# A change to a kernel

A Trainium2 kernel in Tile for eight cores. Each change is traced through the code before it is run; then its result is given, and at the end why.

## The reference

~~~python
import numpy as np
import jax
import jax.numpy as jnp
def _softmax(x, axis=-1):
    return jax.nn.softmax(x, axis=axis)
def _gelu(x):
    return jax.nn.gelu(x, approximate=True)
def _silu(x):
    return jax.nn.silu(x)
def _sigmoid(x):
    return jax.nn.sigmoid(x)
def _layernorm(x, axis=-1, eps=1e-05):
    m = jnp.mean(x, axis=axis, keepdims=True)
    v = jnp.var(x, axis=axis, keepdims=True)
    return (x - m) / jnp.sqrt(v + eps)
def _scatter_add(tgt, idx, src, axis=0):
    return tgt.at[idx].add(src)
def _segment_sum(src, seg, n):
    return jax.ops.segment_sum(src, seg, n)
kernel_name = 'mk_adj_resnorm_d2_adj_r2_271b53'
def setup_float32(seed: int=0):
    np.random.seed(seed)
    _w = jnp.asarray
    def _rec_inputs():
        import jax
        import jax.numpy as jnp
        _gk = jax.random.key(0)
        x = -0.0005207 + 1.001 * jax.random.normal(jax.random.fold_in(_gk, 1), (8, 1024, 128), jnp.float32)
        _w = (1.0 + jnp.arange(1024, dtype=jnp.float32)) ** (-0.5)
        _w = _w / _w.mean()
        _pij = jnp.clip(0.00195312 * _w[:, None] * _w[None, :], 0.0, 1.0)
        _a = jax.random.uniform(jax.random.fold_in(_gk, 2), (1024, 1024)) < _pij
        _a = jnp.logical_or(_a, jnp.swapaxes(_a, -1, -2))
        _af = _a.astype(jnp.float32)
        adj = _af
        return (x, adj)
    x, adj = _rec_inputs()
    def _L0_gnn_setup():
        import jax, jax.numpy as jnp
        import numpy as np
        B, N, F_IN, F_OUT = (8, 1024, 128, 128)
        ALPHA = 0.1
        NEG_BIG = -9000000000000000.0
        def _pair_indices(n):
            m = jnp.arange(n)[:, None] * n + jnp.arange(n)[None, :]
            nn = n * n
            k1, k2 = (2 * m, 2 * m + 1)
            idx1 = jnp.where(k1 < nn, k1 // n, k1 % n)
            idx2 = jnp.where(k2 < nn, k2 // n, k2 % n)
            return (idx1, idx2)
        key = jax.random.key(0)
        k1, k2, k3, k4 = jax.random.split(key, 4)
        x = jax.random.normal(k1, (B, N, F_IN), dtype=jnp.float32)
        adj = jnp.ones((N, N), dtype=jnp.float32) - jnp.eye(N, dtype=jnp.float32)
        others_weight = jax.random.normal(k2, (F_IN, F_OUT), dtype=jnp.float32) * (1.0 / np.sqrt(F_OUT))
        self_weight = jax.random.normal(k3, (F_IN, F_OUT), dtype=jnp.float32) * (1.0 / np.sqrt(F_OUT))
        att_weight = jax.random.normal(k4, (2 * F_OUT, 1), dtype=jnp.float32)
        return {'x': x, 'adj': adj, 'others_weight': others_weight, 'self_weight': self_weight, 'att_weight': att_weight}
    _L0_gnn_all = _L0_gnn_setup()
    _L0_gnn_in = {k: v for k, v in _L0_gnn_all.items() if k in ('others_weight', 'self_weight', 'att_weight')}
    del _L0_gnn_all
    def _L1_gnn_setup():
        import jax, jax.numpy as jnp
        import numpy as np
        B, N, D = (32, 512, 128)
        TIME_STEP = 5
        key = jax.random.key(0)
        ks = jax.random.split(key, 12)
        s2 = 1.0 / np.sqrt(2 * D)
        s1 = 1.0 / np.sqrt(D)
        return {'input': jax.random.normal(ks[0], (B, N, D), jnp.float32), 'in_matrix': jax.random.uniform(ks[1], (N, N), jnp.float32), 'out_matrix': jax.random.uniform(ks[2], (N, N), jnp.float32), 'w3_w': jax.random.normal(ks[3], (D, 2 * D), jnp.float32) * s2, 'w3_b': jnp.zeros((D,), jnp.float32), 'u3_w': jax.random.normal(ks[4], (D, D), jnp.float32) * s1, 'u3_b': jnp.zeros((D,), jnp.float32), 'w4_w': jax.random.normal(ks[5], (D, 2 * D), jnp.float32) * s2, 'w4_b': jnp.zeros((D,), jnp.float32), 'w5_w': jax.random.normal(ks[6], (D, 2 * D), jnp.float32) * s2, 'w5_b': jnp.zeros((D,), jnp.float32), 'u5_w': jax.random.normal(ks[7], (D, D), jnp.float32) * s1, 'u5_b': jnp.zeros((D,), jnp.float32), 'time_step': TIME_STEP}
    _L1_gnn_all = _L1_gnn_setup()
    _L1_gnn_in = {k: v for k, v in _L1_gnn_all.items() if k in ('w3_w', 'w3_b', 'u3_w', 'u3_b', 'w4_w', 'w4_b', 'w5_w', 'w5_b', 'u5_w', 'u5_b')}
    del _L1_gnn_all
    return {'x': x, 'adj': adj, 'L0_gnn_others_weight': _L0_gnn_in['others_weight'], 'L0_gnn_self_weight': _L0_gnn_in['self_weight'], 'L0_gnn_att_weight': _L0_gnn_in['att_weight'], 'L1_gnn_w3_w': _L1_gnn_in['w3_w'], 'L1_gnn_w3_b': _L1_gnn_in['w3_b'], 'L1_gnn_u3_w': _L1_gnn_in['u3_w'], 'L1_gnn_u3_b': _L1_gnn_in['u3_b'], 'L1_gnn_w4_w': _L1_gnn_in['w4_w'], 'L1_gnn_w4_b': _L1_gnn_in['w4_b'], 'L1_gnn_w5_w': _L1_gnn_in['w5_w'], 'L1_gnn_w5_b': _L1_gnn_in['w5_b'], 'L1_gnn_u5_w': _L1_gnn_in['u5_w'], 'L1_gnn_u5_b': _L1_gnn_in['u5_b']}
def reference_float32(x, adj, L0_gnn_others_weight, L0_gnn_self_weight, L0_gnn_att_weight, L1_gnn_w3_w, L1_gnn_w3_b, L1_gnn_u3_w, L1_gnn_u3_b, L1_gnn_w4_w, L1_gnn_w4_b, L1_gnn_w5_w, L1_gnn_w5_b, L1_gnn_u5_w, L1_gnn_u5_b):
    import jax
    import jax.numpy as jnp
    def _L0_gnn_ref(x, adj, others_weight, self_weight, att_weight):
        import jax, jax.numpy as jnp
        import numpy as np
        B, N, F_IN, F_OUT = (8, 1024, 128, 128)
        ALPHA = 0.1
        NEG_BIG = -9000000000000000.0
        def _pair_indices(n):
            m = jnp.arange(n)[:, None] * n + jnp.arange(n)[None, :]
            nn = n * n
            k1, k2 = (2 * m, 2 * m + 1)
            idx1 = jnp.where(k1 < nn, k1 // n, k1 % n)
            idx2 = jnp.where(k2 < nn, k2 // n, k2 % n)
            return (idx1, idx2)
        b, n, _ = x.shape
        f_out = others_weight.shape[1]
        h = x @ others_weight
        a1 = att_weight[:f_out, 0]
        a2 = att_weight[f_out:, 0]
        u1 = h @ a1
        u2 = h @ a2
        idx1, idx2 = _pair_indices(n)
        e = u1[:, idx1] + u2[:, idx2]
        e = jnp.where(e >= 0, e, ALPHA * e)
        att = jnp.where(adj > 0, e, NEG_BIG)
        att = jax.nn.softmax(att, axis=1)
        out = jnp.einsum('bik,bkl->bil', att, h)
        out = out + x @ self_weight
        return out
    def _L1_gnn_ref(input, in_matrix, out_matrix, w3_w, w3_b, u3_w, u3_b, w4_w, w4_b, w5_w, w5_b, u5_w, u5_b, time_step):
        import jax, jax.numpy as jnp
        import numpy as np
        B, N, D = (32, 512, 128)
        TIME_STEP = 5
        def step(h, _):
            m_in = jnp.einsum('nm,bmd->bnd', in_matrix, h)
            m_out = jnp.einsum('nm,bmd->bnd', out_matrix, h)
            av = jnp.concatenate([m_in, m_out], axis=-1)
            u3 = h @ u3_w.T + u3_b
            z = jax.nn.sigmoid(av @ w3_w.T + w3_b + u3)
            r = jax.nn.sigmoid(av @ w4_w.T + w4_b + u3)
            hv = jnp.tanh(av @ w5_w.T + w5_b + (r * h @ u5_w.T + u5_b))
            h = (1.0 - z) * h + z * hv
            return (h, None)
        h, _ = jax.lax.scan(step, input, None, length=time_step)
        return h
    x = _layernorm(x + _L0_gnn_ref(x, adj, L0_gnn_others_weight, L0_gnn_self_weight, L0_gnn_att_weight), axis=-1)
    x = _layernorm(x + _L1_gnn_ref(x, adj, adj, L1_gnn_w3_w, L1_gnn_w3_b, L1_gnn_u3_w, L1_gnn_u3_b, L1_gnn_w4_w, L1_gnn_w4_b, L1_gnn_w5_w, L1_gnn_w5_b, L1_gnn_u5_w, L1_gnn_u5_b, 5), axis=-1)
    return x
_drawn_inputs = setup_float32
def setup_float32(seed=0):
    import zlib
    import numpy as np
    out = dict(_drawn_inputs(seed))
    spreads = {'L1_gnn_w3_b': (0.0, 0.1),
     'L1_gnn_u3_b': (0.0, 0.1),
     'L1_gnn_w4_b': (0.0, 0.8),
     'L1_gnn_w5_b': (0.0, 0.1),
     'L1_gnn_u5_b': (0.0, 0.1)}
    factors = {}
    for name, (base, spread) in spreads.items():
        noise = np.random.default_rng([zlib.crc32(name.encode()), seed]).standard_normal(out[name].shape)
        drawn = base * np.exp(spread * noise) if base else spread * noise
        out[name] = jnp.asarray(drawn.astype(out[name].dtype))
    for name, factor in factors.items():
        out[name] = (out[name] * factor).astype(out[name].dtype)
    return out
def setup_inputs():
    return {k: jnp.asarray(v).astype(jnp.bfloat16) for k, v in setup_float32(0).items()}
def reference(**inputs):
    out = reference_float32(**{k: v.astype(jnp.float32) for k, v in inputs.items()})
    return jax.tree.map(lambda v: v.astype(jnp.bfloat16), out)
~~~

## The kernel

This version passes the check below.

~~~python
import concourse.tile as tile
import concourse.bass as bass
from concourse import mybir
from concourse.masks import make_identity
from concourse.kernels.custom_comms.mesh import tile_mesh_allgather_device
AF = mybir.ActivationFunctionType
OP = mybir.AluOpType
BF = mybir.dt.bfloat16
F32 = mybir.dt.float32
NEG = -9007199254740992.0
EPS = 1e-5
STEPS = 5
def input_shard_spec():
    return {"x": (("core_a", "core_b", "hbm"), None, None)}
def kernel(tc, ins, outs):
    nc = tc.nc
    out = outs[0]
    V, S, G, T = nc.vector, nc.scalar, nc.gpsimd, nc.tensor
    with tc.sbuf_pool(name="sb", bufs=1) as sb, tc.sbuf_pool(name="wk", bufs=2) as wk:
        x_nat = sb.tile([128, 8, 128], BF, name="x_nat")
        nc.sync.dma_start(out=x_nat[:], in_=ins["x"][0].rearrange("(p t) d -> p t d", t=8))
        adj_nat = sb.tile([128, 8, 1024], BF, name="adj_nat")
        adj_v = ins["adj"].rearrange("(p t) c -> p t c", t=8)
        wo = sb.tile([128, 128], BF, name="wo")
        ws = sb.tile([128, 128], BF, name="ws")
        rows = sb.tile([1, 7 * 128], BF, name="rows")
        nc.scalar.dma_start(out=wo[:], in_=ins["L0_gnn_others_weight"][:, :])
        nc.scalar.dma_start(out=rows[:, 0:256], in_=ins["L0_gnn_att_weight"].rearrange("a b -> b a"))
        for q in range(4):
            nc.sync.dma_start(out=adj_nat[:, 2 * q : 2 * q + 2, :], in_=adj_v[:, 2 * q : 2 * q + 2, :])
        nc.scalar.dma_start(out=ws[:], in_=ins["L0_gnn_self_weight"][:, :])
        wl1 = sb.tile([128, 8, 128], BF, name="wl1")
        for i, n in enumerate(["w3", "w4", "w5"]):
            nc.scalar.dma_start(
                out=wl1[:, 2 * i : 2 * i + 2, :], in_=ins[f"L1_gnn_{n}_w"].rearrange("a (c d) -> a c d", c=2)
            )
        nc.scalar.dma_start(out=wl1[:, 6, :], in_=ins["L1_gnn_u3_w"][:, :])
        nc.scalar.dma_start(out=wl1[:, 7, :], in_=ins["L1_gnn_u5_w"][:, :])
        for i, n in enumerate(["w3", "u3", "w4", "w5", "u5"]):
            nc.scalar.dma_start(out=rows[:, 256 + 128 * i : 384 + 128 * i], in_=ins[f"L1_gnn_{n}_b"].rearrange("(o a) -> o a", o=1))
        ident = sb.tile([128, 128], BF, name="ident")
        make_identity(nc, ident[:])
        one = sb.tile([1, 1], BF, name="one")
        V.memset(one[:], 1.0)
        mhalf = sb.tile([128, 4], F32, name="mhalf")
        V.memset(mhalf[:], -0.5)
        adjT = sb.tile([128, 8, 8, 128], BF, name="adjT")
        xT = sb.tile([128, 1024], BF, name="xT")
        h_sb = sb.tile([128, 8, 128], BF, name="h_sb")
        h0 = sb.tile([128, 8, 128], BF, name="h0")
        hT0 = sb.tile([128, 1024], BF, name="hT0")
        bias = sb.tile([128, 3], F32, name="bias")
        wT = sb.tile([128, 5, 128], BF, name="wT")
        with tc.psum_pool(name="psw", bufs=1) as psw, tc.psum_pool(name="psa", bufs=2) as psa, tc.psum_pool(
            name="psy", bufs=1
        ) as psy:
            pw = psw.tile([128, 128], BF, name="pw", tag="w")
            T.transpose(pw[:], wo[:], ident[:])
            woT = sb.tile([128, 128], BF, name="woT")
            V.tensor_copy(woT[:], pw[:])
            pa = psw.tile([128, 16], F32, name="pa", tag="w2")
            for c in range(2):
                T.matmul(pa[:, c : c + 1], rows[:, 128 * c : 128 * c + 128], one[:], start=True, stop=True)
            for c, (a, b) in enumerate([(0, 1), (2, 1), (3, 4)]):
                T.matmul(pa[:, 2 + c : 3 + c], rows[:, 256 + 128 * a : 384 + 128 * a], one[:], start=True, stop=False)
                T.matmul(pa[:, 2 + c : 3 + c], rows[:, 256 + 128 * b : 384 + 128 * b], one[:], start=False, stop=True)
            a12 = sb.tile([128, 2], BF, name="a12")
            V.tensor_copy(a12[:], pa[:, 0:2])
            V.tensor_copy(bias[:], pa[:, 2:5])
            pv = psw.tile([128, 2], F32, name="pv", tag="w")
            T.matmul(pv[:], woT[:], a12[:], start=True, stop=True)
            v12 = sb.tile([128, 2], BF, name="v12")
            V.tensor_copy(v12[:], pv[:])
            vs = sb.tile([128, 1], F32, name="vs")
            V.tensor_reduce(vs[:], pv[:], axis=mybir.AxisListType.X, op=OP.add)
            vrep = sb.tile([128, 64], BF, name="vrep")
            V.tensor_copy(vrep[:], vs[:, 0:1].to_broadcast([128, 64]))
            px = psa.tile([128, 1024], BF, name="px", tag="tr")
            for t in range(8):
                T.transpose(px[:, t * 128 : t * 128 + 128], x_nat[:, t, :], ident[:])
            V.tensor_copy(xT[:], px[:])
            for hf in range(2):
                ph = psa.tile([128, 4, 128], F32, name="ph", tag="tr")
                for t in range(4):
                    tt = 4 * hf + t
                    T.matmul(ph[:, t, :], xT[:, tt * 128 : tt * 128 + 128], wo[:], start=True, stop=True)
                S.copy(h_sb[:, 4 * hf : 4 * hf + 4, :], ph[:])
            xv = xT[:].rearrange("d (tm tb q e) -> d tm tb q e", tm=4, tb=2, e=2)
            pF = psw.tile([128, 2, 4, 64], F32, name="pF", tag="w")
            for b in range(2):
                for th in range(2):
                    T.matmul(pF[64 * b : 64 * b + 64, th, :, :], vrep[:], xv[:, :, b, :, th], start=True, stop=True)
            F = sb.tile([128, 8, 64], F32, name="F")
            F1 = sb.tile([128, 8, 64], F32, name="F1")
            pFv = pF[:].rearrange("p a b c -> p (a b) c")
            S.mul(F1[:], pFv, 0.1)
            V.tensor_tensor(F[:], pFv, F1[:], OP.max)
            pg = psw.tile([128, 8], F32, name="pg", tag="w2")
            for t in range(8):
                for hf in range(2):
                    o = pg[64 * hf : 64 * hf + 64, t : t + 1]
                    T.matmul(o, xv[:, t % 4, 0, :, t // 4], v12[:, 0:1], start=True, stop=False)
                    T.matmul(o, xv[:, t % 4, 1, :, t // 4], v12[:, 1:2], start=False, stop=True)
            g = sb.tile([128, 8], F32, name="g")
            g1 = sb.tile([128, 8], F32, name="g1")
            S.mul(g1[:], pg[:], 0.1)
            V.tensor_tensor(g[:], pg[:], g1[:], OP.max)
            for s in range(8):
                pt = psa.tile([128, 8, 128], BF, name="pt", tag="tr")
                av = adj_nat[:, s, :].rearrange("p (q t) -> p t q", t=8)
                for t in range(8):
                    T.transpose(pt[:, t, :], av[:, t, :], ident[:])
                if s % 2:
                    V.tensor_copy(adjT[:, :, s, :], pt[:])
                else:
                    S.copy(adjT[:, :, s, :], pt[:])
            for i in range(5):
                pw = psw.tile([128, 128], F32, name="pw2", tag="w")
                if i < 3:
                    T.matmul(pw[:], wl1[:, 2 * i, :], ident[:], start=True, stop=False)
                    T.matmul(pw[:], wl1[:, 2 * i + 1, :], ident[:], start=False, stop=True)
                else:
                    T.matmul(pw[:], wl1[:, 3 + i, :], ident[:], start=True, stop=True)
                S.copy(wT[:, i, :], pw[:])
            B = sb.tile([128, 8, 8, 64], BF, name="B")
            mk = sb.tile([128, 8, 8, 64], BF, name="mk")
            cnt = sb.tile([128, 8], F32, name="cnt")
            for t in range(8):
                V.tensor_scalar(B[:, t], adjT[:, t, :, 0:64], 0.0, NEG, OP.is_le, OP.mult)
                V.tensor_scalar(
                    mk[:, t], adjT[:, t, :, 64:128], 0.0, 0.0, OP.is_gt, OP.add, accum_out=cnt[:, t : t + 1]
                )
            M0 = sb.tile([128, 8], F32, name="M0")
            t2 = sb.tile([128, 8], F32, name="t2")
            V.scalar_tensor_tensor(M0[:], cnt[:], 0.0, g[:], OP.is_gt, OP.mult)
            V.tensor_scalar(t2[:], cnt[:], 0.0, NEG, OP.is_le, OP.mult)
            V.tensor_tensor(M0[:], M0[:], t2[:], OP.add)
            M = sb.tile([128, 8], F32, name="M")
            nM = sb.tile([128, 8], F32, name="nM")
            w = sb.tile([128, 8], F32, name="w")
            wn = sb.tile([128, 8], F32, name="wn")
            Zt = sb.tile([128, 8], F32, name="Zt")
            Z = sb.tile([128, 8], F32, name="Z")
            E = sb.tile([128, 8, 8, 128], BF, name="E")
            hs = sb.tile([128, 8, 128], BF, name="hs")
            y = [psy.tile([128, 4, 128], F32, name=f"y{i}") for i in range(2)]
            for i in range(2):
                T.matmul(y[i][:], ident[:], x_nat[:, 4 * i : 4 * i + 4, :], start=True, stop=False)
                for t in range(4):
                    tt = 4 * i + t
                    T.matmul(y[i][:, t, :], xT[:, tt * 128 : tt * 128 + 128], ws[:], start=False, stop=False)
            for t in range(8):
                c = slice(t, t + 1)
                L = wk.tile([128, 8, 64], F32, name="L")
                V.tensor_tensor_reduce(L[:], B[:, t], F[:], 1.0, M0[:, c], OP.add, OP.max, M[:, c])
                V.tensor_scalar(nM[:, c], M[:, c], -1.0, None, OP.mult)
                S.activation(E[:, t, :, 0:64], L[:], AF.Exp, bias=nM[:, c], accum_out=Zt[:, c])
                S.activation(w[:, c], M0[:, c], AF.Exp, bias=nM[:, c])
                V.tensor_scalar(wn[:, c], M[:, c], NEG, None, OP.is_le)
                V.tensor_scalar(E[:, t, :, 64:128], mk[:, t], w[:, c], wn[:, c], OP.mult, OP.add)
                V.scalar_tensor_tensor(Z[:, c], cnt[:, c], w[:, c], Zt[:, c], OP.mult, OP.add)
                V.scalar_tensor_tensor(Z[:, c], wn[:, c], 512.0, Z[:, c], OP.mult, OP.add)
                V.reciprocal(Z[:, c], Z[:, c])
                V.tensor_scalar(hs[:, t, :], h_sb[:, t, :], Z[:, c], None, OP.mult)
                for tp in range(8):
                    T.matmul(y[tp // 4][:, tp % 4, :], E[:, t, tp, :], hs[:, t, :], start=False, stop=(t == 7 and tp % 4 == 3))
            def layernorm(ys, hf, dst, name):
                st = wk.tile([128, 4, 6], F32, name="st" + name, tag="st")
                mv = wk.tile([128, 4, 2], F32, name="mv" + name, tag="mv")
                rs = wk.tile([128, 4], F32, name="rs" + name, tag="rs")
                for t in range(4):
                    V.bn_stats(st[:, t, :], ys[:, t, :])
                    V.bn_aggr(mv[:, t, :], st[:, t, :])
                V.tensor_scalar(rs[:], mv[:, :, 1], EPS, None, OP.add)
                G.tensor_tensor(rs[:], rs[:], mhalf[:], OP.pow)
                for t in range(4):
                    V.tensor_scalar(
                        dst[:, 4 * hf + t, :], ys[:, t, :], mv[:, t, 0:1], rs[:, t : t + 1], OP.subtract, OP.mult
                    )
            for hf in range(2):
                layernorm(y[hf], hf, h0, f"a{hf}")
                ptr = psa.tile([128, 512], BF, name="ptr", tag="tr")
                for t in range(4):
                    T.transpose(ptr[:, t * 128 : t * 128 + 128], h0[:, 4 * hf + t, :], ident[:])
                S.copy(hT0[:, 512 * hf : 512 * hf + 512], ptr[:])
        with tc.psum_pool(name="pm", bufs=2) as pm, tc.psum_pool(name="pg", bufs=2) as pg:
            hT, hn = hT0, h0
            for step in range(STEPS):
                m_sb = wk.tile([128, 1024], BF, name="m_sb")
                r_sb = wk.tile([128, 1024], BF, name="r_sb")
                z_sb = wk.tile([128, 1024], BF, name="z_sb")
                v_sb = wk.tile([128, 1024], BF, name="v_sb")
                rh = wk.tile([128, 1024], BF, name="rh")
                zh = wk.tile([128, 1024], BF, name="zh")
                hT2 = wk.tile([128, 1024], BF, name="hT2")
                hn2 = wk.tile([128, 8, 128], BF, name="hn2")
                mp = []
                for hf in range(2):
                    sl = slice(512 * hf, 512 * hf + 512)
                    mm = pm.tile([128, 512], F32, name="mm", tag="m")
                    for t in range(8):
                        T.matmul(mm[:], hn[:, t, :], adjT[:, t, 4 * hf : 4 * hf + 4, :], start=t == 0, stop=t == 7)
                    V.tensor_copy(m_sb[:, sl], mm[:])
                for hf in range(2):
                    sl = slice(512 * hf, 512 * hf + 512)
                    pr = pg.tile([128, 512], F32, name="pr", tag="r")
                    T.matmul(pr[:], wT[:, 3, :], hT[:, sl], start=True, stop=False)
                    T.matmul(pr[:], wT[:, 1, :], m_sb[:, sl], start=False, stop=True)
                    S.activation(r_sb[:, sl], pr[:], AF.Sigmoid, bias=bias[:, 1:2])
                    pz = pg.tile([128, 512], F32, name="pz", tag="z")
                    T.matmul(pz[:], wT[:, 3, :], hT[:, sl], start=True, stop=False)
                    T.matmul(pz[:], wT[:, 0, :], m_sb[:, sl], start=False, stop=True)
                    S.activation(z_sb[:, sl], pz[:], AF.Sigmoid, bias=bias[:, 0:1])
                    V.tensor_tensor(rh[:, sl], r_sb[:, sl], hT[:, sl], OP.mult)
                    hv = pm.tile([128, 512], F32, name="hv", tag="m")
                    T.matmul(hv[:], wT[:, 2, :], m_sb[:, sl], start=True, stop=False)
                    T.matmul(hv[:], wT[:, 4, :], rh[:, sl], start=False, stop=True)
                    S.activation(v_sb[:, sl], hv[:], AF.Tanh, bias=bias[:, 2:3])
                    V.tensor_tensor(zh[:, sl], z_sb[:, sl], hT[:, sl], OP.mult)
                    V.tensor_tensor(zh[:, sl], hT[:, sl], zh[:, sl], OP.subtract)
                    V.tensor_tensor(hT2[:, sl], z_sb[:, sl], v_sb[:, sl], OP.mult)
                    V.tensor_tensor(hT2[:, sl], hT2[:, sl], zh[:, sl], OP.add)
                    if step < STEPS - 1:
                        ptr = pg.tile([128, 512], BF, name="ptr2", tag="t")
                        for t in range(4):
                            tt = 4 * hf + t
                            T.transpose(ptr[:, t * 128 : t * 128 + 128], hT2[:, tt * 128 : tt * 128 + 128], ident[:])
                        S.copy(hn2[:, 4 * hf : 4 * hf + 4, :], ptr[:].rearrange("p (a b) -> p a b", a=4))
                    else:
                        py = pg.tile([128, 4, 128], F32, name="py", tag="t")
                        T.matmul(py[:], ident[:], h0[:, 4 * hf : 4 * hf + 4, :], start=True, stop=False)
                        for t in range(4):
                            tt = 4 * hf + t
                            T.matmul(py[:, t, :], hT2[:, tt * 128 : tt * 128 + 128], ident[:], start=False, stop=t == 3)
                        layernorm(py, hf, hn2, f"b{hf}")
                hT, hn = hT2, hn2
        every = sb.tile([128, 8, 1024], BF, name="every")
        with tc.collective(replica_groups=[list(range(8))], shared_outs=[every[:]], sems=1) as cc:
            (recv,) = cc.sems
            inc = cc.remote_dma_broadcast_einops(
                every[:], hn[:].rearrange("p a b -> p (a b)"), remote_sem=recv, repeat="R p f -> S p R f"
            )
            cc.wait_inc(recv, inc, acquire=[every[:]])
        nc.sync.dma_start(
            out=out.rearrange("b (p t) d -> p b (t d)", t=8), in_=every[:]
        )
~~~

## The check

Each version is built for the chip and then run in the instruction-level simulator with its race detector on. The run must end, and the outputs must be finite and agree with the reference within bounds. A version can fail by a data race, a semaphore race, a deadlock, NaN or inf, wrong values, a read of memory that it has not written, or a refusal by the build. The simulator fills memory that was never written with NaN and refuses most reads of bytes that still belong to an earlier tile. Tile gives a tile its slot at its first write; tiles of one tag take their slots in the order in which the code first writes them, while other ready work may be reordered; a deadlock over slots is found when the kernel is built.

## Change 1, to the kernel above

~~~diff
--- before.py
+++ after.py
@@ -17,168 +17,157 @@
     out = outs[0]
     V, S, G, T = nc.vector, nc.scalar, nc.gpsimd, nc.tensor
     with tc.sbuf_pool(name="sb", bufs=1) as sb, tc.sbuf_pool(name="wk", bufs=2) as wk:
-        x_nat = sb.tile([128, 8, 128], BF, name="x_nat")
-        nc.sync.dma_start(out=x_nat[:], in_=ins["x"][0].rearrange("(p t) d -> p t d", t=8))
-        adj_nat = sb.tile([128, 8, 1024], BF, name="adj_nat")
-        adj_v = ins["adj"].rearrange("(p t) c -> p t c", t=8)
+        xT = sb.tile([128, 1024], BF, name="xT")
+        adjT = sb.tile([128, 8, 1024], BF, name="adjT")
         wo = sb.tile([128, 128], BF, name="wo")
         ws = sb.tile([128, 128], BF, name="ws")
-        rows = sb.tile([1, 7 * 128], BF, name="rows")
+        arep = sb.tile([128, 2, 128], BF, name="arep")
+        rows = sb.tile([1, 5 * 128], BF, name="rows")
+        wraw = sb.tile([128, 8, 128], BF, name="wraw")
+        wT = sb.tile([128, 5, 128], BF, name="wT")
+        adj = ins["adj"]
+        X = nc.sync.dma_start_transpose
+        X(out=xT[:], in_=ins["x"][0])
         nc.scalar.dma_start(out=wo[:], in_=ins["L0_gnn_others_weight"][:, :])
-        nc.scalar.dma_start(out=rows[:, 0:256], in_=ins["L0_gnn_att_weight"].rearrange("a b -> b a"))
-        for q in range(4):
-            nc.sync.dma_start(out=adj_nat[:, 2 * q : 2 * q + 2, :], in_=adj_v[:, 2 * q : 2 * q + 2, :])
+        nc.scalar.dma_start(
+            out=arep[:], in_=ins["L0_gnn_att_weight"].rearrange("(o c p) b -> o c (p b)", o=1, c=2).to_broadcast([128, 2, 128])
+        )
+        for lo, hi in [(0, 1), (1, 2), (2, 4), (4, 6), (6, 8)]:
+            X(out=adjT[:, lo:hi, :], in_=adj[:, 128 * lo : 128 * hi])
         nc.scalar.dma_start(out=ws[:], in_=ins["L0_gnn_self_weight"][:, :])
-        wl1 = sb.tile([128, 8, 128], BF, name="wl1")
         for i, n in enumerate(["w3", "w4", "w5"]):
-            nc.scalar.dma_start(
-                out=wl1[:, 2 * i : 2 * i + 2, :], in_=ins[f"L1_gnn_{n}_w"].rearrange("a (c d) -> a c d", c=2)
-            )
-        nc.scalar.dma_start(out=wl1[:, 6, :], in_=ins["L1_gnn_u3_w"][:, :])
-        nc.scalar.dma_start(out=wl1[:, 7, :], in_=ins["L1_gnn_u5_w"][:, :])
+            X(out=wraw[:, 2 * i : 2 * i + 2, :], in_=ins[f"L1_gnn_{n}_w"][:, :])
+        X(out=wT[:, 3, :], in_=ins["L1_gnn_u3_w"][:, :])
+        X(out=wT[:, 4, :], in_=ins["L1_gnn_u5_w"][:, :])
         for i, n in enumerate(["w3", "u3", "w4", "w5", "u5"]):
-            nc.scalar.dma_start(out=rows[:, 256 + 128 * i : 384 + 128 * i], in_=ins[f"L1_gnn_{n}_b"].rearrange("(o a) -> o a", o=1))
+            nc.sync.dma_start(out=rows[:, 128 * i : 128 * i + 128], in_=ins[f"L1_gnn_{n}_b"].rearrange("(o a) -> o a", o=1))
         ident = sb.tile([128, 128], BF, name="ident")
         make_identity(nc, ident[:])
         one = sb.tile([1, 1], BF, name="one")
         V.memset(one[:], 1.0)
+        epsb = sb.tile([128, 1], F32, name="epsb")
+        V.memset(epsb[:], EPS)
         mhalf = sb.tile([128, 4], F32, name="mhalf")
         V.memset(mhalf[:], -0.5)
-        adjT = sb.tile([128, 8, 8, 128], BF, name="adjT")
-        xT = sb.tile([128, 1024], BF, name="xT")
+        warm = sb.tile([128, 512], BF, name="warm")
+        V.memset(warm[:], 0.0)
+        lnj = sb.tile([128, 1], F32, name="lnj")
+        S.activation(lnj[:], epsb[:], AF.Ln)
         h_sb = sb.tile([128, 8, 128], BF, name="h_sb")
         h0 = sb.tile([128, 8, 128], BF, name="h0")
         hT0 = sb.tile([128, 1024], BF, name="hT0")
         bias = sb.tile([128, 3], F32, name="bias")
-        wT = sb.tile([128, 5, 128], BF, name="wT")
         with tc.psum_pool(name="psw", bufs=1) as psw, tc.psum_pool(name="psa", bufs=2) as psa, tc.psum_pool(
             name="psy", bufs=1
         ) as psy:
-            pw = psw.tile([128, 128], BF, name="pw", tag="w")
-            T.transpose(pw[:], wo[:], ident[:])
-            woT = sb.tile([128, 128], BF, name="woT")
-            V.tensor_copy(woT[:], pw[:])
-            pa = psw.tile([128, 16], F32, name="pa", tag="w2")
+            vf = sb.tile([128, 3], F32, name="vf")
+            v12 = sb.tile([128, 2], BF, name="v12")
             for c in range(2):
-                T.matmul(pa[:, c : c + 1], rows[:, 128 * c : 128 * c + 128], one[:], start=True, stop=True)
-            for c, (a, b) in enumerate([(0, 1), (2, 1), (3, 4)]):
-                T.matmul(pa[:, 2 + c : 3 + c], rows[:, 256 + 128 * a : 384 + 128 * a], one[:], start=True, stop=False)
-                T.matmul(pa[:, 2 + c : 3 + c], rows[:, 256 + 128 * b : 384 + 128 * b], one[:], start=False, stop=True)
-            a12 = sb.tile([128, 2], BF, name="a12")
-            V.tensor_copy(a12[:], pa[:, 0:2])
-            V.tensor_copy(bias[:], pa[:, 2:5])
-            pv = psw.tile([128, 2], F32, name="pv", tag="w")
-            T.matmul(pv[:], woT[:], a12[:], start=True, stop=True)
-            v12 = sb.tile([128, 2], BF, name="v12")
-            V.tensor_copy(v12[:], pv[:])
-            vs = sb.tile([128, 1], F32, name="vs")
-            V.tensor_reduce(vs[:], pv[:], axis=mybir.AxisListType.X, op=OP.add)
-            vrep = sb.tile([128, 64], BF, name="vrep")
-            V.tensor_copy(vrep[:], vs[:, 0:1].to_broadcast([128, 64]))
-            px = psa.tile([128, 1024], BF, name="px", tag="tr")
-            for t in range(8):
-                T.transpose(px[:, t * 128 : t * 128 + 128], x_nat[:, t, :], ident[:])
-            V.tensor_copy(xT[:], px[:])
+                vj = wk.tile([128, 128], F32, name="vj")
+                V.tensor_tensor_reduce(vj[:], wo[:], arep[:, c, :], 1.0, 0.0, OP.mult, OP.add, vf[:, c : c + 1])
+            V.tensor_copy(v12[:], vf[:, 0:2])
+            V.tensor_tensor(vf[:, 2:3], vf[:, 0:1], vf[:, 1:2], OP.add)
+            vrep = sb.tile([128, 128], BF, name="vrep")
+            V.tensor_copy(vrep[:], vf[:, 2:3].to_broadcast([128, 128]))
+            nF = sb.tile([128, 2, 512], F32, name="nF")
+            nF1 = sb.tile([128, 2, 512], F32, name="nF1")
+            xe = xT[:].rearrange("d (i e) -> d e i", e=2)
+            g = sb.tile([128, 8], F32, name="g")
+            ng = sb.tile([128, 8], F32, name="ng")
+            pg = psw.tile([128, 4], F32, name="pg", tag="w2")
+            for b in range(2):
+                pF = psa.tile([128, 512], F32, name="pF", tag="tr")
+                T.matmul(pF[:], vrep[:], xe[:, b, :], start=True, stop=True)
+                S.mul(nF1[:, b, :], pF[:], -0.1)
+                V.scalar_tensor_tensor(nF[:, b, :], pF[:], -1.0, nF1[:, b, :], OP.mult, OP.min)
+                if b == 0:
+                    for t in range(4):
+                        for e in range(2):
+                            T.matmul(
+                                pg[:, t : t + 1], xe[:, e, 128 * t : 128 * t + 128], v12[:, e : e + 1], start=e == 0, stop=e == 1
+                            )
+                    g1 = sb.tile([128, 4], F32, name="g1")
+                    V.tensor_scalar(g1[:], pg[:], 0.1, None, OP.mult)
+                    for r in range(2):
+                        V.tensor_tensor(g[:, 4 * r : 4 * r + 4], pg[:], g1[:], OP.max)
+                    V.tensor_scalar(ng[:], g[:], -1.0, None, OP.mult)
             for hf in range(2):
                 ph = psa.tile([128, 4, 128], F32, name="ph", tag="tr")
                 for t in range(4):
                     tt = 4 * hf + t
                     T.matmul(ph[:, t, :], xT[:, tt * 128 : tt * 128 + 128], wo[:], start=True, stop=True)
                 S.copy(h_sb[:, 4 * hf : 4 * hf + 4, :], ph[:])
-            xv = xT[:].rearrange("d (tm tb q e) -> d tm tb q e", tm=4, tb=2, e=2)
-            pF = psw.tile([128, 2, 4, 64], F32, name="pF", tag="w")
-            for b in range(2):
-                for th in range(2):
-                    T.matmul(pF[64 * b : 64 * b + 64, th, :, :], vrep[:], xv[:, :, b, :, th], start=True, stop=True)
-            F = sb.tile([128, 8, 64], F32, name="F")
-            F1 = sb.tile([128, 8, 64], F32, name="F1")
-            pFv = pF[:].rearrange("p a b c -> p (a b) c")
-            S.mul(F1[:], pFv, 0.1)
-            V.tensor_tensor(F[:], pFv, F1[:], OP.max)
-            pg = psw.tile([128, 8], F32, name="pg", tag="w2")
-            for t in range(8):
-                for hf in range(2):
-                    o = pg[64 * hf : 64 * hf + 64, t : t + 1]
-                    T.matmul(o, xv[:, t % 4, 0, :, t // 4], v12[:, 0:1], start=True, stop=False)
-                    T.matmul(o, xv[:, t % 4, 1, :, t // 4], v12[:, 1:2], start=False, stop=True)
-            g = sb.tile([128, 8], F32, name="g")
-            g1 = sb.tile([128, 8], F32, name="g1")
-            S.mul(g1[:], pg[:], 0.1)
-            V.tensor_tensor(g[:], pg[:], g1[:], OP.max)
-            for s in range(8):
-                pt = psa.tile([128, 8, 128], BF, name="pt", tag="tr")
-                av = adj_nat[:, s, :].rearrange("p (q t) -> p t q", t=8)
-                for t in range(8):
-                    T.transpose(pt[:, t, :], av[:, t, :], ident[:])
-                if s % 2:
-                    V.tensor_copy(adjT[:, :, s, :], pt[:])
-                else:
-                    S.copy(adjT[:, :, s, :], pt[:])
-            for i in range(5):
-                pw = psw.tile([128, 128], F32, name="pw2", tag="w")
-                if i < 3:
-                    T.matmul(pw[:], wl1[:, 2 * i, :], ident[:], start=True, stop=False)
-                    T.matmul(pw[:], wl1[:, 2 * i + 1, :], ident[:], start=False, stop=True)
-                else:
-                    T.matmul(pw[:], wl1[:, 3 + i, :], ident[:], start=True, stop=True)
-                S.copy(wT[:, i, :], pw[:])
-            B = sb.tile([128, 8, 8, 64], BF, name="B")
-            mk = sb.tile([128, 8, 8, 64], BF, name="mk")
-            cnt = sb.tile([128, 8], F32, name="cnt")
-            for t in range(8):
-                V.tensor_scalar(B[:, t], adjT[:, t, :, 0:64], 0.0, NEG, OP.is_le, OP.mult)
-                V.tensor_scalar(
-                    mk[:, t], adjT[:, t, :, 64:128], 0.0, 0.0, OP.is_gt, OP.add, accum_out=cnt[:, t : t + 1]
-                )
-            M0 = sb.tile([128, 8], F32, name="M0")
-            t2 = sb.tile([128, 8], F32, name="t2")
-            V.scalar_tensor_tensor(M0[:], cnt[:], 0.0, g[:], OP.is_gt, OP.mult)
-            V.tensor_scalar(t2[:], cnt[:], 0.0, NEG, OP.is_le, OP.mult)
-            V.tensor_tensor(M0[:], M0[:], t2[:], OP.add)
-            M = sb.tile([128, 8], F32, name="M")
-            nM = sb.tile([128, 8], F32, name="nM")
-            w = sb.tile([128, 8], F32, name="w")
-            wn = sb.tile([128, 8], F32, name="wn")
-            Zt = sb.tile([128, 8], F32, name="Zt")
-            Z = sb.tile([128, 8], F32, name="Z")
-            E = sb.tile([128, 8, 8, 128], BF, name="E")
-            hs = sb.tile([128, 8, 128], BF, name="hs")
             y = [psy.tile([128, 4, 128], F32, name=f"y{i}") for i in range(2)]
             for i in range(2):
-                T.matmul(y[i][:], ident[:], x_nat[:, 4 * i : 4 * i + 4, :], start=True, stop=False)
+                T.matmul(y[i][:], warm[:, 0:128], warm[:], start=True, stop=False)
                 for t in range(4):
                     tt = 4 * i + t
+                    T.matmul(y[i][:, t, :], xT[:, tt * 128 : tt * 128 + 128], ident[:], start=False, stop=False)
                     T.matmul(y[i][:, t, :], xT[:, tt * 128 : tt * 128 + 128], ws[:], start=False, stop=False)
+            B = sb.tile([128, 8, 1024], BF, name="B")
+            E = sb.tile([128, 8, 1024], BF, name="E")
+            hs = sb.tile([128, 8, 128], BF, name="hs")
+            sg, nM0, nM, gM, Zt, Zb, Z = (sb.tile([128, 8], F32, name=n) for n in ("sg", "nM0", "nM", "gM", "Zt", "Zb", "Z"))
+            def stage_a(t):
+                c = slice(t, t + 1)
+                V.tensor_scalar(B[:, t], adjT[:, t], 0.0, -NEG, OP.is_le, OP.mult)
+                cj = wk.tile([128, 512], BF, name="cj")
+                V.tensor_scalar(cj[:], B[:, t, 512:1024], 2.0, -(2.0**54 - 2.0**44), OP.mult, OP.add, accum_out=sg[:, c])
+                V.tensor_tensor(nM0[:, c], sg[:, c], ng[:, c], OP.max)
+            def stage_b(t):
+                c = slice(t, t + 1)
+                L = wk.tile([128, 512], F32, name="L")
+                V.tensor_tensor_reduce(L[:], B[:, t, 0:512], nF[:, t // 4], 1.0, nM0[:, c], OP.add, OP.min, nM[:, c])
+                V.tensor_tensor(gM[:, c], g[:, c], nM[:, c], OP.add)
+                S.activation(E[:, t, 0:512], L[:], AF.Exp, bias=nM[:, c], scale=-1.0, accum_out=Zt[:, c])
+                S.activation(E[:, t, 512:1024], B[:, t, 512:1024], AF.Exp, bias=gM[:, c], scale=-1.0, accum_out=Zb[:, c])
+            def stage_c(t):
+                c = slice(t, t + 1)
+                V.tensor_tensor(Z[:, c], Zt[:, c], Zb[:, c], OP.add)
+                V.tensor_scalar(hs[:, t, :], h_sb[:, t, :], Z[:, c], None, OP.divide)
+                for tp in range(8):
+                    T.matmul(
+                        y[tp // 4][:, tp % 4, :], E[:, t, 128 * tp : 128 * tp + 128], hs[:, t, :], start=False,
+                        stop=(t == 7 and tp % 4 == 3),
+                    )
+            stage_a(0)
             for t in range(8):
-                c = slice(t, t + 1)
-                L = wk.tile([128, 8, 64], F32, name="L")
-                V.tensor_tensor_reduce(L[:], B[:, t], F[:], 1.0, M0[:, c], OP.add, OP.max, M[:, c])
-                V.tensor_scalar(nM[:, c], M[:, c], -1.0, None, OP.mult)
-                S.activation(E[:, t, :, 0:64], L[:], AF.Exp, bias=nM[:, c], accum_out=Zt[:, c])
-                S.activation(w[:, c], M0[:, c], AF.Exp, bias=nM[:, c])
-                V.tensor_scalar(wn[:, c], M[:, c], NEG, None, OP.is_le)
-                V.tensor_scalar(E[:, t, :, 64:128], mk[:, t], w[:, c], wn[:, c], OP.mult, OP.add)
-                V.scalar_tensor_tensor(Z[:, c], cnt[:, c], w[:, c], Zt[:, c], OP.mult, OP.add)
-                V.scalar_tensor_tensor(Z[:, c], wn[:, c], 512.0, Z[:, c], OP.mult, OP.add)
-                V.reciprocal(Z[:, c], Z[:, c])
-                V.tensor_scalar(hs[:, t, :], h_sb[:, t, :], Z[:, c], None, OP.mult)
-                for tp in range(8):
-                    T.matmul(y[tp // 4][:, tp % 4, :], E[:, t, tp, :], hs[:, t, :], start=False, stop=(t == 7 and tp % 4 == 3))
-            def layernorm(ys, hf, dst, name):
+                if t < 7:
+                    stage_a(t + 1)
+                stage_b(t)
+                if t > 0:
+                    stage_c(t - 1)
+            stage_c(7)
+            G.tensor_tensor(
+                wT[:, 0:3, :],
+                wraw[:].rearrange("p (a b) c -> p a b c", b=2)[:, 0:3, 0, :],
+                wraw[:].rearrange("p (a b) c -> p a b c", b=2)[:, 0:3, 1, :],
+                OP.add,
+            )
+            pb = psw.tile([128, 3], F32, name="pb", tag="w2")
+            for c, (i, j) in enumerate([(0, 1), (2, 1), (3, 4)]):
+                T.matmul(pb[:, c : c + 1], rows[:, 128 * i : 128 * i + 128], one[:], start=True, stop=False)
+                T.matmul(pb[:, c : c + 1], rows[:, 128 * j : 128 * j + 128], one[:], start=False, stop=True)
+            S.copy(bias[:], pb[:])
+            def layernorm(ys, hf, dst, name, pow_act):
                 st = wk.tile([128, 4, 6], F32, name="st" + name, tag="st")
                 mv = wk.tile([128, 4, 2], F32, name="mv" + name, tag="mv")
                 rs = wk.tile([128, 4], F32, name="rs" + name, tag="rs")
                 for t in range(4):
                     V.bn_stats(st[:, t, :], ys[:, t, :])
                     V.bn_aggr(mv[:, t, :], st[:, t, :])
-                V.tensor_scalar(rs[:], mv[:, :, 1], EPS, None, OP.add)
-                G.tensor_tensor(rs[:], rs[:], mhalf[:], OP.pow)
+                if pow_act:
+                    S.activation(rs[:], mv[:, :, 1], AF.Ln, bias=epsb[:])
+                    S.activation(rs[:], rs[:], AF.Exp, scale=-0.5)
+                else:
+                    V.tensor_scalar(rs[:], mv[:, :, 1], EPS, None, OP.add)
+                    G.tensor_tensor(rs[:], rs[:], mhalf[:], OP.pow)
                 for t in range(4):
                     V.tensor_scalar(
                         dst[:, 4 * hf + t, :], ys[:, t, :], mv[:, t, 0:1], rs[:, t : t + 1], OP.subtract, OP.mult
                     )
             for hf in range(2):
-                layernorm(y[hf], hf, h0, f"a{hf}")
+                layernorm(y[hf], hf, h0, f"a{hf}", True)
                 ptr = psa.tile([128, 512], BF, name="ptr", tag="tr")
                 for t in range(4):
                     T.transpose(ptr[:, t * 128 : t * 128 + 128], h0[:, 4 * hf + t, :], ident[:])
@@ -199,7 +188,7 @@
                     sl = slice(512 * hf, 512 * hf + 512)
                     mm = pm.tile([128, 512], F32, name="mm", tag="m")
                     for t in range(8):
-                        T.matmul(mm[:], hn[:, t, :], adjT[:, t, 4 * hf : 4 * hf + 4, :], start=t == 0, stop=t == 7)
+                        T.matmul(mm[:], hn[:, t, :], adjT[:, t, 512 * hf : 512 * hf + 512], start=t == 0, stop=t == 7)
                     V.tensor_copy(m_sb[:, sl], mm[:])
                 for hf in range(2):
                     sl = slice(512 * hf, 512 * hf + 512)
@@ -228,11 +217,11 @@
                         S.copy(hn2[:, 4 * hf : 4 * hf + 4, :], ptr[:].rearrange("p (a b) -> p a b", a=4))
                     else:
                         py = pg.tile([128, 4, 128], F32, name="py", tag="t")
-                        T.matmul(py[:], ident[:], h0[:, 4 * hf : 4 * hf + 4, :], start=True, stop=False)
                         for t in range(4):
-                            tt = 4 * hf + t
-                            T.matmul(py[:, t, :], hT2[:, tt * 128 : tt * 128 + 128], ident[:], start=False, stop=t == 3)
-                        layernorm(py, hf, hn2, f"b{hf}")
+                            for j, q in enumerate((hT0, hT2)):
+                                qv = q[:, sl].rearrange("d (p t) -> d t p", t=4)
+                                T.matmul(py[:, t, :], qv[:, t, :], ident[:], start=j == 0, stop=j == 1)
+                        layernorm(py, hf, hn2, f"b{hf}", False)
                 hT, hn = hT2, hn2
         every = sb.tile([128, 8, 1024], BF, name="every")
         with tc.collective(replica_groups=[list(range(8))], shared_outs=[every[:]], sems=1) as cc:
@@ -241,6 +230,7 @@
                 every[:], hn[:].rearrange("p a b -> p (a b)"), remote_sem=recv, repeat="R p f -> S p R f"
             )
             cc.wait_inc(recv, inc, acquire=[every[:]])
-        nc.sync.dma_start(
-            out=out.rearrange("b (p t) d -> p b (t d)", t=8), in_=every[:]
-        )
+        for hf in range(2):
+            nc.sync.dma_start(
+                out=out.rearrange("b (h p t) d -> h p b (t d)", h=2, t=4)[hf], in_=every[:, :, 512 * hf : 512 * hf + 512]
+            )
~~~

### Trace

1. Hunks in order.
- Inputs: `x_nat` and `adj_nat` go. `xT`, `adjT` (now [128, 8, 1024]), `wraw` and `wT[:, 3:5]` are filled by `nc.sync.dma_start_transpose`. `arep` is a broadcast load; `rows` shrinks to 5*128.
- New constants: `epsb`, `warm`, `lnj`.
- Attention vectors move to `V.tensor_tensor_reduce`; `pF` moves to tag `tr`; `pg` is [128, 4] in `w2`.
- `y` is opened by a matmul on `warm`; masking becomes `stage_a/b/c` with negated signs.
- `wT[:, 0:3]` comes from a GpSimd add, `bias` from `pb`; the first layernorm uses Ln and Exp.
- `mm` indexes `adjT` flat. The last step builds `py` from `hT0` and `hT2` in a new row order, and the store becomes two DMAs.

2. Node order. The old row was 8p+t; the new `xT` column is the natural row. `X(out=adjT[:, lo:hi, :], in_=adj[:, 128*lo:128*hi])` turns [1024, 128w] into [128, w, 1024], so adjT[p, t, i] = adj[i, 128t+p] when blocks go in column order. Widths 1, 1, 2, 2, 2 cover t = 0..7. `wraw[:, 2i:2i+2, :]` receives [128, 256] as two blocks likewise. Every element is bf16, the row counts are 1024 or 128, both multiples of 16, and the destinations are SBUF at 256-byte steps. The Trainium skill's DMA page allows transposes from SP or ACT under these limits; it does not say how the builder spreads a wide input over a 3-D destination. That point remains a small doubt.

3. Can two transposing streams meet? All ten transposes issue from `nc.sync`, so there is one stream. The DMA page's corruption needs two streams. The remote broadcast at the end reads `hn`, which depends on all the transposes feeding this core's result; Tile also serializes transposes against remote-DMA sends. No second stream is present.

4. Attention indices. For i < 512, 2m//n = 2i + (k >= 512), and idx2 gives the same row. `xe = "d (i e) -> d e i"`, so `xe[:, b, :]` holds rows 2i+b, and `nF[:, t // 4]` picks b = 0 for t = 0..3 and 1 for t = 4..7. For i >= 512, idx1 = 2k mod 1024 and idx2 = that plus 1. `pg[:, t]` uses `xe[:, 0, 128t:...]` with v12 column 0 and `xe[:, 1, ...]` with column 1; k and k+512 share it, and `for r in range(2)` writes both halves of `g`. The index algebra agrees.

5. Who writes the vectors? `vf[:, c]` = sum over f of wo[d, f]*a_c[f], which is wo @ a_c; `arep` is [1, 2, 128] broadcast on partitions. `vf[:, 2:3]` is the sum, `vrep` repeats it over 128 columns, and `pF` is 128 rows of 512 fp32, exactly one bank. `nF` = min(-pF, -0.1 pF) = -leaky. At most one tensor input is from PSUM in each VectorE instruction. All are written before being read.

6. `sg` in `stage_a`. B is 0 or 2^53, exact in bf16. Per element: masked 2^54-(2^54-2^44) = 2^44; unmasked -(2^54-2^44), ten significant bits, exact in fp32. The old use, `OP.is_gt, OP.add, accum_out=cnt`, with scalar 0.0, shows the accumulator adding but cannot show whether scalar2 enters each element; `mk` being an elementwise result fits per-element application. With c unmasked of 512: 2^53 - c*2^54. All masked gives 2^53; c = 1 gives -2^53. Partial sums are multiples of 2^44 below 2^63, whose fp32 spacing is 2^40 or less, so they are exact. `nM0 = max(sg, ng)` is 2^53 or -g, as wanted.

7. Can exp overflow? L = B + nF; 2^53 plus a small number rounds to 2^53 (spacing 2^30). Normal column: nM = -M, the top gives exp(F-M), and the bottom exp(g-M) with M >= g wherever one is unmasked. Bottom all masked: gM may be positive, but -2^53 + gM gives 0. Top all masked: nM = -g, and the top gives 0. Everything masked: nM = gM = 2^53, both exponents are 0, E = 1, and Z = 1024, the reference's uniform column. Z is at least about 1, so the divide is safe.

8. Accumulation in `y`. The first matmul multiplies zeros of `warm` (memset, all 512 columns) with start=True over the bank, setting every column's bit; `xT` times `ident`, `ws` and E terms then add. By the PSUM page a first_mm clears the bank's bits, and no later start touches `y`. The last stop is at t = 7, tp = 3 and 7. In `pg`, `pb` and `py` each column group opens and closes before the next starts, so a cleared bit never cuts a partial sum.

9. Slots and banks. `tr` has two slots: pF0, pF1, ph0, ph1, ptr0, ptr1, each read out by ACT or DVE. `w2`: pg then pb, pg read into `g1` and `g` first. Banks: 1 + 2 + 2 = 5 of 8. `cj`, `vj` and `L` rotate over two slots; `cj` and `vj` have no reader, so release waits on their writer alone. The seven tiles in the generator carry distinct names, like `y0` and `y1`. No cycle appears.

10. GRU weights. `wraw[p, 2i+c, a]` = w[a, 128c+p]; the GpSimd add of SBUF halves gives the same sum as the old pair of matmuls; slots 6 and 7 of `wraw` are sliced away by `0:3`, so unwritten bytes go unread. `bias` pairs (0,1), (2,1), (3,4) map to w3+u3, w4+u3, w5+u5, matching the uses in z, r and tanh.

11. Output order. `qv = "d (p t) -> d t p"`, t = 4: py[p, t] is row 512hf+4p+t of hT0 + hT2; for p = 127, t = 3, hf = 1 that is 1023. `hn2[:, 4hf+t]` lands at free offset 512hf+128t. The store `"b (h p t) d -> h p b (t d)"` reads row 512h+4p+t from `every[:, :, 512hf:...]`. The orders match.

12. Layernorm: Ln(var+eps) with `epsb` as a [128, 1] bias, then Exp with scale -0.5, gives the inverse root; var+eps is positive. The second norm keeps the GpSimd pow with `mhalf`.

13. Weighing: no race, unwritten read or wrong index was found. The riskiest new access is the 3-D transposed load of `adjT`, matched by the natural indexing in `adjT[:, t, 512*hf:...]`; `OP.divide` and the scalar2 accumulation carry lesser doubt. The forecast is a pass.

Verdict before the run: it passes the check (chance of passing: 76 in 100).

### Result

The version produced NaN or inf.

~~~text
concourse.bass_interp.WorkerFailure: Worker process crashed during simulation: 1 (exit code 1), 2 (exit code 1), 3 (exit code 1), 4 (exit code 1), 5 (exit code 1), 6 (exit code 1), 7 (exit code 1), 8 (exit code 1)
Worker 1 raised bass_rust.NonfiniteError: dt.bfloat16@B_223_set+512:[[8192, 128], [1, 512]]_acted has 2 nonfinite elements, 0.0030517578125%
(The other workers' errors are in this exception's `raised`, and on stderr.)
~~~

## Trying a fix

The message reports 2 nonfinite values in 128 x 512 after the activation on `B` at offset 512: the lower-half Exp of `stage_b(0)`. An unmasked element there has B = 0 and gives exp(gM), so gM is huge. That fits one column with its upper half all masked and two lower edges: `nM` is then `nM0` unless that reaches 2^53. The likely cause is that the accumulating `tensor_scalar` applies scalar2 once, not per element. The sum is then 510*2^54 - (2^54 - 2^44) instead of 2^53 - 2*2^54, so `sg`, `nM` and `gM` turn large and exp overflows. The `cj` line set this off. A repair must supply 2^53 only for an empty lower half. Counting with scalar2 = 0.0, as the passing kernel did, then mapping the count elementwise, works under either meaning.

~~~diff
--- before.py
+++ after.py
@@ -113,5 +113,6 @@
                 V.tensor_scalar(B[:, t], adjT[:, t], 0.0, -NEG, OP.is_le, OP.mult)
                 cj = wk.tile([128, 512], BF, name="cj")
-                V.tensor_scalar(cj[:], B[:, t, 512:1024], 2.0, -(2.0**54 - 2.0**44), OP.mult, OP.add, accum_out=sg[:, c])
+                V.tensor_scalar(cj[:], adjT[:, t, 512:1024], 0.0, 0.0, OP.is_gt, OP.add, accum_out=sg[:, c])
+                V.tensor_scalar(sg[:, c], sg[:, c], -(2.0**54), 2.0**53, OP.mult, OP.add)
                 V.tensor_tensor(nM0[:, c], sg[:, c], ng[:, c], OP.max)
             def stage_b(t):
~~~

The count c is an exact integer up to 512, and 2^53 - c*2^54 is exact in fp32: 2^53 for c = 0, at most -2^53 otherwise. So `nM0` is -g whenever a lower edge exists, `gM` cannot exceed 0 there, and exp stays at most 1. No tile is added, only one [128, 1] instruction per stage. The remaining risk is a fault hidden behind this early stop: the block order of the wide transposes, `OP.divide`, or the new output order. Chance of passing: 82 in 100.

The patched version stopped with an error in the simulator.

~~~text
concourse.bass_interp.WorkerFailure: Worker process crashed during simulation: 1 (exit code 1), 2 (exit code 1), 3 (exit code 1), 4 (exit code 1), 5 (exit code 1), 6 (exit code 1), 7 (exit code 1), 8 (exit code 1)
Worker 1 raised NotImplementedError: DVE TensorScalarPtr wait:S[DVE_88]>=33 out=[dt.bfloat16@hs_225_set:[[1024, 128], [1, 128]]] in=[dt.bfloat16@h_sb_142_set:[[1024, 128], [1, 128]], dt.float32@Z_232_set:[[8, 128], [1, 1]]] op0=AluOpType.divide reverse0=False op1=AluOpType.bypass reverse1=False apply_transpose=False is_tensor_scalar_addr=False is_scalar_tensor_tensor=False is_tensor_tensor_scan=False negate_second_output=False  update:S[DVE_88]++1 layer=timed_kernel: divide has no VectorE implementation on trn2 (neuron-cc rejects it); use GpSimd
(The other workers' errors are in this exception's `raised`, and on stderr.)
~~~

### A second try, on top of the first

The first fault is gone: stage 0's exponentials passed, and a second fault that it hid now shows, so the first patch stands. The message stops at a VectorE instruction with output `hs`, inputs `h_sb` and `Z` and `op0=AluOpType.divide`, and says that divide has no VectorE implementation on trn2. The line is the `V.tensor_scalar` with `OP.divide` in `stage_c`, which the change brought in place of `V.reciprocal` and a multiply. It is the only divide printed. A repair has to supply h divided by Z with operations that VectorE has. The message offers GpSimd, but the pair from the passing kernel, reciprocal of `Z[:, c]` in place and then `OP.mult`, is known to run here on the same shapes and dtypes and keeps the work on VectorE.

~~~diff
--- before.py
+++ after.py
@@ -126,5 +126,6 @@
                 c = slice(t, t + 1)
                 V.tensor_tensor(Z[:, c], Zt[:, c], Zb[:, c], OP.add)
-                V.tensor_scalar(hs[:, t, :], h_sb[:, t, :], Z[:, c], None, OP.divide)
+                V.reciprocal(Z[:, c], Z[:, c])
+                V.tensor_scalar(hs[:, t, :], h_sb[:, t, :], Z[:, c], None, OP.mult)
                 for tp in range(8):
                     T.matmul(
~~~

Both instructions ran in the passing kernel with these shapes. `Z` is positive and finite: a fully masked column gives 1024, any other at least about 1, so the reciprocal is finite. Only `stage_c` reads `Z[:, c]`, so writing in place loses nothing, and no tile is added. What stays open is the block order of the wide transposes and, among what lies later, the GpSimd add over `wraw`, the Ln and Exp norm, the last step's row order and the split store, which the trace found consistent. Chance of passing: 86 in 100.

The patched version passed the check.

The run confirms that both hunks together pass; it was not run on a chip. The patch cures both faults. The first hunk ran without the second and got past the overflow, but never passed alone. The runs do not tell whether scalar2 entered the row sum once or not at all; the count makes that irrelevant. Given up are the single-instruction mask sum and the direct divide. The code shows no other place to mend.

## Why change 1 failed

With `accum_out`, the second operator reduces along the row and scalar2 does not enter each element; this is read from the code and the runs. The old scalar2 of 0.0 hid it. VectorE on trn2 has no divide, as the second message states; the old reciprocal and multiply avoided it. On a chip that reduces likewise, with exp infinite at 2^53 and the division done in a way that VectorE has, `Z` would be infinite and `hs` 0 for such a column, and the matmul would multiply an infinite element of `E` by that 0, which gives NaN. No chip was run.

The trace in hindsight. Step 6 went wrong. It noted that the old line "cannot show whether scalar2 enters each element", then chose per-element application because `mk` "fits" it. With scalar 0.0 in that line, both readings give the same `mk` and `cnt`, so it was no evidence.

The printed line did offer a hint: `OP.is_gt, OP.add, accum_out=cnt` names no other operator for the reduction, so `OP.add` could be the reducer. It was no proof, since `accum_out=Zt[:, c]` of the activation sums with no operator named. Working the second reading by hand, with the constant entering once, c = 1 gives 510*2^54 + 2^44, which is positive, so the max in `nM0` would no longer pick -g.

Step 7 inherited the error. "M >= g wherever one is unmasked" rests on step 6. "Z is at least about 1" sets only a lower bound, and the fault made `Z` infinite. Its case list also joined an all-masked top to "nM = -g", the very value that was lost. Its "so the divide is safe" weighed only the value of Z, not whether VectorE has the operation.

Step 13 called the accumulation and `OP.divide` lesser doubts. Both proved to be faults, and the first kept the second out of sight. The patched version takes both away, and the 3-D transposed load that the step called riskiest passed unchanged.

Step 3 also miscounted: "All ten transposes" are eleven, one for `xT`, five for `adjT`, three for `wraw` and two for `wT`. All of them do issue from `nc.sync`, so its conclusion of one stream stands.

To carry over. When a `tensor_scalar` with `accum_out` gains a nonzero second scalar, work the row result by hand with the second operator as the reducer. An earlier use with scalar 0.0 does not show that the scalar enters each element. When an engine is given an operator that the passing code never used on it, ask whether the engine has it, apart from whether its operands are safe.
